# A change to a kernel

A Trainium2 kernel in Tile for eight cores. Each change is traced through the code before it is run; then its result is given, and at the end why.

## The inputs

From the reference program:

~~~python
kernel_name = 'mk_flamingo_gated_d1_seqx_r8_1472a2'
~~~

The reference program's inputs, by name, type and shape, before any split over the cores:

~~~text
x: bfloat16 [4, 256, 256]
ctx_2048: bfloat16 [4, 1601, 256]
g_xattn: bfloat16 [1]
g_ffn: bfloat16 [1]
L0_xattn_Wq: bfloat16 [256, 256]
L0_xattn_bq: bfloat16 [256]
L0_xattn_Wkv: bfloat16 [256, 512]
L0_xattn_bkv: bfloat16 [512]
L0_xattn_Wp: bfloat16 [256, 256]
L0_xattn_bp: bfloat16 [256]
L0_ffn_router_w: bfloat16 [64, 256]
L0_ffn_gate_up_proj: bfloat16 [64, 128, 256]
L0_ffn_down_proj: bfloat16 [64, 256, 64]
L0_ffn_shared_gate_w: bfloat16 [64, 256]
L0_ffn_shared_up_w: bfloat16 [64, 256]
L0_ffn_shared_down_w: bfloat16 [256, 64]
L0_ffn_shared_expert_gate_w: bfloat16 [1, 256]
~~~

## The kernel

This version passes the check below.

~~~python
import math
import concourse.bass as bass
import concourse.tile as tile
from concourse import mybir
f32 = mybir.dt.float32
bf16 = mybir.dt.bfloat16
f16 = mybir.dt.float16
ALU = mybir.AluOpType
ACT = mybir.ActivationFunctionType
AX = mybir.AxisListType
PSUM = bass.MemoryType.PSUM
RG = [list(range(8))]
NCH = 51
QB = 256
NQB = 4
MAGIC = 12582912.0
LN255 = math.log(255.0)
PAD = -30000.0
LEAD = 15
AXES = ("core_a", "core_b", "hbm")
def input_shard_spec():
    return {
        "L0_ffn_gate_up_proj": (AXES, None, None),
        "L0_ffn_down_proj": (AXES, None, None),
    }
def kernel(tc, ins, outs):
    nc = tc.nc
    ET = mybir.EngineType
    from contextlib import ExitStack
    with ExitStack() as es:
        cp = es.enter_context(tc.tile_pool(name="const", bufs=1))
        wk = es.enter_context(tc.tile_pool(name="work", bufs=2))
        pp = es.enter_context(tc.tile_pool(name="ps", bufs=1, space=PSUM))
        with tc.manual_schedule(engines={ET.PE, ET.Activation, ET.DVE, ET.Pool}):
            body(tc, nc, ins, outs, cp, wk, pp)
def body(tc, nc, ins, outs, cp, wk, pp):
    out = outs[0][:, :, :].flatten_outer_dims()
    x = ins["x"][:, :, :].flatten_outer_dims()
    ctx = ins["ctx_2048"][:, :, :].flatten_outer_dims()
    def ps2(shape=(128, 1024), dt=f32):
        return pp.tile(list(shape), dt, tag="mx", name="mx", bufs=2)
    def ps1(shape=(128, 512), dt=f32):
        return pp.tile(list(shape), dt, tag="st", name="st", bufs=3)
    def psa(shape=(128, 512), dt=f32):
        return pp.tile(list(shape), dt, tag="acc", name="acc", bufs=1)
    pid = nc.sync.partition_id()
    wqkv = cp.tile([128, 2, 768], bf16, name="wqkv")
    nc.scalar.dma_start(out=wqkv[:, :, 256:768], in_=ins["L0_xattn_Wkv"][:, :].rearrange("(k p) n -> p k n", p=128))
    bkv = cp.tile([128, 512], bf16, name="bkv")
    nc.vector.memset(bkv[:], 0.0)
    nc.scalar.dma_start(out=bkv[0:1, :], in_=ins["L0_xattn_bkv"][:].unsqueeze(0))
    nc.scalar.dma_start(out=wqkv[:, :, 0:256], in_=ins["L0_xattn_Wq"][:, :].rearrange("(k p) n -> p k n", p=128))
    bqb = cp.tile([128, 256], bf16, name="bqb")
    nc.scalar.dma_start(out=bqb[:], in_=ins["L0_xattn_bq"][:].unsqueeze(0).to_broadcast([128, 256]))
    xt = cp.tile([128, 256], bf16, name="xt")
    nc.sync.dma_start(out=xt[:], in_=x[bass.ds(pid * 128, 128), :])
    cxl = wk.tile([128, 7, 256], bf16, tag="c35", name="cxl", bufs=2)
    cmain = ctx[0:6144, :].rearrange("(i r) f -> r i f", i=6)
    nc.sync.dma_start(out=cxl[:, 6, :], in_=ctx[bass.ds(pid * 19 + 6143, 128), :])
    nc.sync.dma_start(out=cxl[:, 0:2, :], in_=cmain[bass.ds(pid * 128, 128), 0:2, :])
    nc.sync.dma_start(out=cxl[:, 2:6, :], in_=cmain[bass.ds(pid * 128, 128), 2:6, :])
    gts = cp.tile([128, 2, 1], bf16, name="gts")
    nc.sync.dma_start(out=gts[:, 0, :], in_=ins["g_xattn"][:].unsqueeze(0).to_broadcast([128, 1]))
    nc.sync.dma_start(out=gts[:, 1, :], in_=ins["g_ffn"][:].unsqueeze(0).to_broadcast([128, 1]))
    gun = cp.tile([128, 8, 256], bf16, name="gun")
    nc.sync.dma_start(out=gun[:], in_=ins["L0_ffn_gate_up_proj"][:, :, :].rearrange("e n f -> n e f"))
    dn = cp.tile([128, 2, 8, 64], bf16, name="dn")
    for k in range(2):
        nc.sync.dma_start(out=dn[:, k], in_=ins["L0_ffn_down_proj"][:, k * 128:(k + 1) * 128, :].rearrange("e p i -> p e i"))
    wp = cp.tile([32, 8, 256], bf16, name="wp")
    nc.sync.dma_start(out=wp[:], in_=ins["L0_xattn_Wp"][:, :].rearrange("(r p) f -> p r f", p=32))
    bp = cp.tile([1, 256], bf16, name="bp")
    nc.sync.dma_start(out=bp[:], in_=ins["L0_xattn_bp"][:].unsqueeze(0))
    rwn = cp.tile([65, 256], bf16, name="rwn")
    nc.sync.dma_start(out=rwn[0:64, :], in_=ins["L0_ffn_router_w"][:, :])
    nc.sync.dma_start(out=rwn[64:65, :], in_=ins["L0_ffn_shared_expert_gate_w"][:, :])
    sgun = cp.tile([128, 256], bf16, name="sgun")
    nc.sync.dma_start(out=sgun[0:64, :], in_=ins["L0_ffn_shared_gate_w"][:, :])
    nc.sync.dma_start(out=sgun[64:128, :], in_=ins["L0_ffn_shared_up_w"][:, :])
    sdn = cp.tile([128, 2, 64], bf16, name="sdn")
    nc.sync.dma_start(out=sdn[:], in_=ins["L0_ffn_shared_down_w"][:, :].rearrange("(k p) i -> p k i", p=128))
    xm = cp.tile([128, NQB, 256], bf16, name="xm")
    xmv = x.rearrange("(q s) f -> s q f", q=NQB)
    for j in range(4):
        nc.sync.dma_start(out=xm[32 * j:32 * j + 32], in_=xmv[bass.ds(pid * 32, 32), :, :])
    identf = cp.tile([128, 128], f32, name="identf")
    nc.gpsimd.memset(identf[:], 1.0)
    nc.gpsimd.affine_select(out=identf[:], in_=identf[:], compare_op=ALU.is_equal, fill=0.0, base=0, pattern=[[-1, 128]], channel_multiplier=1)
    identb = cp.tile([128, 128], bf16, name="identb")
    nc.gpsimd.tensor_copy(identb[:], identf[:])
    identh = cp.tile([128, 128], f16, name="identh")
    nc.gpsimd.tensor_copy(identh[:], identf[:])
    onesb = cp.tile([128, 128], bf16, name="onesb")
    nc.gpsimd.memset(onesb[:], 1.0)
    chalf = cp.tile([128, 1], f32, name="chalf")
    nc.gpsimd.memset(chalf[:], -0.5)
    cmagic = cp.tile([128, 1], f32, name="cmagic")
    nc.gpsimd.memset(cmagic[:], MAGIC)
    cnmagic = cp.tile([128, 1], f32, name="cnmagic")
    nc.gpsimd.memset(cnmagic[:], -MAGIC)
    onesh = cp.tile([128, 32], f16, name="onesh")
    nc.gpsimd.memset(onesh[:], 1.0)
    c1024 = cp.tile([128, 128], f16, name="c1024")
    nc.gpsimd.memset(c1024[:], 1024.0)
    qaug = cp.tile([128, 8, 2, 4, 32], f16, name="qaug")
    kaug = cp.tile([128, 2, NCH, 32], f16, name="kaug")
    padm = cp.tile([128, 2], f32, name="padm")
    def late_constants():
        nc.gpsimd.memset(qaug[:], 0.0)
        nc.gpsimd.memset(qaug[:, :, :, :, 18:19], 1.0)
        nc.gpsimd.memset(kaug[:], 0.0)
        nc.gpsimd.memset(kaug[:, :, :, 16:18], 1.0)
        nc.gpsimd.memset(padm[:], 0.0)
        nc.gpsimd.affine_select(out=padm[:, 0:1], in_=padm[:, 0:1], compare_op=ALU.is_ge, fill=PAD, base=-1, pattern=[[0, 1]], channel_multiplier=1)
        nc.gpsimd.affine_select(out=padm[:, 1:2], in_=padm[:, 1:2], compare_op=ALU.is_ge, fill=PAD, base=-14, pattern=[[0, 1]], channel_multiplier=1)
        nc.gpsimd.affine_select(out=padm[:, 1:2], in_=padm[:, 1:2], compare_op=ALU.is_ge, fill=PAD, base=18, pattern=[[0, 1]], channel_multiplier=-1)
        for h in range(2):
            nc.gpsimd.tensor_copy(kaug[:, h, 48, 18:19], padm[:, 0:1])
            nc.gpsimd.tensor_copy(kaug[:, h, 50, 18:19], padm[:, 1:2])
    sel = cp.tile([128, 2, 16], f32, name="sel")
    sel1 = cp.tile([128, 2], f32, name="sel1")
    sel4 = cp.tile([128, 32], f32, name="sel4")
    def selectors():
        for j in range(4):
            rows = slice(32 * j, 32 * j + 32)
            for h in range(2):
                nc.gpsimd.tensor_copy(sel[rows, h, :], identf[rows, 32 * j + 16 * h:32 * j + 16 * h + 16])
            nc.gpsimd.tensor_copy(sel1[rows, :], identf[rows, 32 * j:32 * j + 2])
            nc.gpsimd.tensor_copy(sel4[rows, :], identf[rows, 32 * j:32 * j + 32])
    ksend = wk.tile([128, 8, 8, 32], f16, tag="c4", name="ksend", bufs=4)
    vsend = cp.tile([128, 8, 7, 32], f32, name="vsend")
    xT = cp.tile([128, 2, 128], bf16, name="xT")
    cxT = wk.tile([128, 7, 2, 128], bf16, tag="c35", name="cxT", bufs=2)
    s6 = cp.tile([128, 6], f32, name="s6")
    mv = cp.tile([128, 2], f32, name="mv")
    ve = cp.tile([128, 1], f32, name="ve")
    rs4 = cp.tile([128, 1], f32, name="rs4")
    bq4 = cp.tile([128, 256], f32, name="bq4")
    def ctx_tr(c0, c1, eng):
        pt = ps1((128, 4, 2, 128), bf16)
        for c in range(c0, c1):
            for k in range(2):
                nc.tensor.transpose(pt[:, c - c0, k, :], cxl[:, c, k * 128:(k + 1) * 128], identb[:])
        f = nc.scalar.copy if eng == 0 else nc.vector.tensor_copy
        f(cxT[:, c0:c1], pt[:, 0:c1 - c0])
    def kv_proj(dst, c):
        nc.tensor.matmul(dst, lhsT=onesb[:], rhs=bkv[:], start=True, stop=False)
        for k in range(2):
            nc.tensor.matmul(dst, lhsT=cxT[:, c, k, :], rhs=wqkv[:, k, 256:768], start=False, stop=(k == 1))
    def quant(dst, src, g0, n):
        sh = [128, n, 16]
        sc = wk.tile(sh, f32, name=f"qs{n}")
        rc = wk.tile(sh, f32, name=f"qr{n}")
        t1 = wk.tile(sh + [16], f32, name=f"qt{n}")
        s4 = src.rearrange("p n (g d) -> p n g d", d=16)
        nc.vector.tensor_reduce(out=sc[:], in_=s4, axis=AX.X, op=ALU.max, apply_absolute_value=True)
        nc.vector.tensor_scalar(out=sc[:], in0=sc[:], scalar1=1.0 / 127.0, scalar2=1e-8, op0=ALU.mult, op1=ALU.max)
        nc.vector.reciprocal(rc[:], sc[:])
        nc.vector.tensor_tensor(out=t1[:], in0=s4, in1=rc[:].unsqueeze(3).to_broadcast(sh + [16]), op=ALU.mult)
        fl = t1[:].rearrange("p n g d -> p (n g d)")
        nc.scalar.activation(fl, fl, ACT.Identity, bias=cmagic[:])
        yield
        nc.vector.tensor_scalar(out=fl, in0=fl, scalar1=MAGIC - 127.0, scalar2=MAGIC + 127.0, op0=ALU.max, op1=ALU.min)
        for i in range(n):
            nc.vector.scalar_tensor_tensor(
                out=ksend[:, :, g0 + i, :].rearrange("p s (h d) -> p s h d", h=2),
                in0=t1[:, i].rearrange("p (s h) d -> p s h d", h=2), scalar=-MAGIC,
                in1=sc[:, i].rearrange("p (s h) -> p s h", h=2).unsqueeze(3).to_broadcast([128, 8, 2, 16]),
                op0=ALU.add, op1=ALU.mult)
        yield
    nc.vector.bn_stats(s6[:], xt[:])
    nc.vector.bn_aggr(mv[:], s6[:])
    nc.vector.tensor_scalar(out=ve[:], in0=mv[:, 1:2], scalar1=1e-5, scalar2=None, op0=ALU.add)
    nc.gpsimd.tensor_tensor(out=rs4[:], in0=ve[:], in1=chalf[:], op=ALU.pow)
    nc.gpsimd.tensor_scalar(out=rs4[:], in0=rs4[:], scalar1=-0.25, scalar2=0.0, op0=ALU.mult, op1=ALU.add)
    nc.gpsimd.tensor_scalar(out=bq4[:], in0=bqb[:], scalar1=0.25, scalar2=0.0, op0=ALU.mult, op1=ALU.add)
    late_constants()
    def kvpair(cs):
        t = ps2((128, 2, 512))
        for n, c in enumerate(cs):
            kv_proj(t[:, n, :], c)
        return t
    def vout(t, n, c):
        nc.scalar.copy(vsend[:, :, c, :], t[:, n, 256:512].rearrange("p (s m) -> p s m", s=8))
    pt = ps1((128, 4, 2, 128), bf16)
    for k in range(2):
        nc.tensor.transpose(pt[:, 1, k, :], xt[:, k * 128:(k + 1) * 128], identb[:])
    for k in range(2):
        nc.tensor.transpose(pt[:, 0, k, :], cxl[:, 6, k * 128:(k + 1) * 128], identb[:])
    nc.scalar.copy(xT[:], pt[:, 1])
    nc.scalar.copy(cxT[:, 6], pt[:, 0])
    ctx_tr(0, 2, 0)
    ctx_tr(2, 6, 1)
    pcs = psa()
    for k in range(2):
        nc.tensor.matmul(pcs[:, 0:256], lhsT=onesb[:], rhs=wqkv[:, k, 0:256], start=(k == 0), stop=(k == 1))
    csb = cp.tile([128, 256], f32, name="csb")
    nc.scalar.copy(csb[:], pcs[:, 0:256])
    tD = ps2((128, 2, 512))
    for k in range(2):
        nc.tensor.matmul(tD[:, 1, 0:256], lhsT=xT[:, k, :], rhs=wqkv[:, k, 0:256], start=(k == 0), stop=(k == 1))
    kv_proj(tD[:, 0, :], 6)
    kq = cp.tile([128, 2, 256], f32, name="kq")
    nc.vector.scalar_tensor_tensor(out=kq[:, 1, :], in0=csb[:], scalar=mv[:, 0:1], in1=tD[:, 1, 0:256], op0=ALU.mult, op1=ALU.subtract)
    nc.vector.scalar_tensor_tensor(out=kq[:, 1, :], in0=kq[:, 1, :], scalar=rs4[:], in1=bq4[:], op0=ALU.mult, op1=ALU.add)
    nc.scalar.copy(kq[:, 0, :], tD[:, 0, 0:256])
    vout(tD, 0, 6)
    qD = quant(None, kq[:], 6, 2)
    tA = kvpair((0, 1))
    next(qD)
    qA = quant(None, tA[:, :, 0:256], 0, 2)
    next(qA)
    next(qD)
    vout(tA, 0, 0)
    vout(tA, 1, 1)
    tB = kvpair((2, 3))
    qB = quant(None, tB[:, :, 0:256], 2, 2)
    next(qB)
    next(qA)
    vout(tB, 0, 2)
    vout(tB, 1, 3)
    tC = kvpair((4, 5))
    qC = quant(None, tC[:, :, 0:256], 4, 2)
    next(qC)
    next(qB)
    next(qC)
    vout(tC, 0, 4)
    vout(tC, 1, 5)
    recvk = wk.tile([128, 8, 256], f16, tag="c4", name="recvk", bufs=4)
    recvv = cp.tile([128, 8, 224], f32, name="recvv")
    with tc.collective(replica_groups=RG, shared_outs=[recvk[:]], sems=1) as cc:
        inc = cc.remote_dma_broadcast_einops(recvk[:], ksend[:].rearrange("p s c n -> p (s c n)"), remote_sem=cc.sems[0], rearrange="R p (S t) -> S p R t")
        cc.wait_inc(cc.sems[0], inc, acquire=[recvk[:]])
    with tc.collective(replica_groups=RG, shared_outs=[recvv[:]], sems=1) as cc:
        inc = cc.remote_dma_broadcast_einops(recvv[:], vsend[:].rearrange("p s c n -> p (s c n)"), remote_sem=cc.sems[0], rearrange="R p (S t) -> S p R t")
        cc.wait_inc(cc.sems[0], inc, acquire=[recvv[:]])
    selectors()
    rk = recvk[:].rearrange("p r (c h d) -> p r c h d", c=8, h=2)
    KT = [cp.tile([128, 1920], f16, name=f"KT{h}") for h in range(2)]
    QT1 = [cp.tile([128, 1024], f16, name=f"QT1_{h}") for h in range(2)]
    QT2 = [cp.tile([128, 1024], f16, name=f"QT2_{h}") for h in range(2)]
    def k_copy(h, eng, i0, i1):
        for i in range(i0, i1):
            eng(kaug[:, h, 8 * i:8 * i + 8, 0:16], rk[:, :, i, h, :])
    def k_rest(h, eng):
        for c, r in ((48, 0), (49, 7), (50, 6)):
            eng(kaug[:, h, c, 0:16], rk[:, r, 6, h, :])
    def k_tr(h, b, eng):
        pt = ps1((128, 4, 128), f16)
        for i in range(4):
            c = (b * 4 + i) * 4
            nc.tensor.transpose(pt[:, i, :], kaug[:, h, c:c + 4, :].rearrange("p c n -> p (c n)"), identh[:])
        eng(KT[h][:, b * 512:(b + 1) * 512], pt[:].rearrange("p i n -> p (i n)"))
    def k_tr_rest(h, eng):
        pt = ps1((32, 3, 128), f16)
        for i in range(3):
            nc.tensor.transpose(pt[:, i, :], kaug[:, h, 48 + i, :], identh[:])
        eng(KT[h][0:32, 1536:1920], pt[:].rearrange("p i n -> p (i n)"))
    def q_copy(h, eng):
        for rep in range(4):
            eng(qaug[:, :, h, rep, 0:16], rk[:, :, 7, h, :])
    def qtr(dst, t, h):
        nc.tensor.transpose(dst, qaug[:, t, h, :, :].rearrange("p r c -> p (r c)"), identh[:])
    def q_tr(h, t0, n, eng):
        pt = ps1((128, 512), f16)
        for t in range(n):
            qtr(pt[:, t * 128:(t + 1) * 128], t0 + t, h)
        eng(QT1[h][:, t0 * 128:(t0 + n) * 128], pt[:, 0:n * 128])
    V, S, G = nc.vector.tensor_copy, nc.scalar.copy, nc.gpsimd.tensor_copy
    q_copy(0, V)
    k_copy(0, V, 0, 6)
    k_rest(0, S)
    q_tr(0, 0, 2, S)
    k_tr(0, 0, V)
    k_tr(0, 1, S)
    k_tr(0, 2, S)
    k_tr_rest(0, S)
    q_copy(1, S)
    k_copy(1, G, 0, 6)
    k_rest(1, G)
    pmax = cp.tile([128, 2, 8, 8], f32, name="pmax")
    nm = cp.tile([128, 2, 8], f32, name="nm")
    vi = cp.tile([128, NCH, 32], f16, name="vi")
    svb = cp.tile([128, 32], f32, name="svb")
    corr = cp.tile([128, 32], f32, name="corr")
    units = [(qb, h) for qb in range(NQB) for h in range(2)]
    def p1_steps(qb, h):
        lt = lambda j, t: QT1[h][32 * j:32 * j + 32, t * 128:(t + 1) * 128]
        kt = lambda j, a, b: KT[h][32 * j:32 * j + 32, a:b]
        def full(t, g):
            def f():
                two = ps2()
                j0, blk = 2 * (g % 2), g // 2
                for q in range(2):
                    nc.tensor.matmul(two[:, q * 512:(q + 1) * 512], lhsT=lt(j0 + q, t), rhs=kt(j0 + q, blk * 512, (blk + 1) * 512), start=True, stop=True)
                nc.vector.tensor_reduce(out=pmax[:, h, t, g:g + 1], in_=two[:], axis=AX.X, op=ALU.max)
            return f
        def rest():
            two = ps2((128, 2, 512))
            ts = slice(2 * qb, 2 * qb + 2)
            for i in range(2):
                nc.tensor.matmul(two[:, i, 0:275], lhsT=lt(0, 2 * qb + i), rhs=kt(0, 1536, 1811), start=True, stop=True)
            nc.vector.tensor_reduce(out=pmax[:, h, ts, 6], in_=two[:, :, 0:275], axis=AX.X, op=ALU.max)
            nc.vector.tensor_reduce(out=nm[:, h, ts], in_=pmax[:, h, ts, 0:7], axis=AX.X, op=ALU.max, negate=True)
            nb4 = nm[:, h, ts].unsqueeze(2).to_broadcast([128, 2, 4])
            nc.vector.tensor_scalar(out=qaug[:, ts, h, :, 16], in0=nb4, scalar1=LN255, scalar2=None, op0=ALU.add)
            nc.vector.scalar_tensor_tensor(out=qaug[:, ts, h, :, 17], in0=nb4, scalar=LN255, in1=qaug[:, ts, h, :, 16], op0=ALU.add, op1=ALU.subtract)
        return [full(2 * qb + g // 6, g % 6) for g in range(12)] + [rest]
    def qt2(qb, h):
        pt = ps1((128, 256), f16)
        for t2 in range(2):
            qtr(pt[:, t2 * 128:(t2 + 1) * 128], 2 * qb + t2, h)
        nc.scalar.copy(QT2[h][:, qb * QB:(qb + 1) * QB], pt[:])
    lo = [(((0, 2 * b), (0, 2 * b + 1)), ((1, 2 * b), (1, 2 * b + 1))) for b in range(6)]
    hi = [(((2, 2 * b), (2, 2 * b + 1)), ((3, 2 * b), (3, 2 * b + 1))) for b in range(6)]
    last = (((0, 12), (0, 13)), ((0, 14),))
    cid = lambda j, i: 4 * i + j if i < 12 else 36 + i
    accS = {}
    orecvs = {}
    ust = {}
    def st_fill(u, k, prs):
        qb, h = units[u]
        d = ust[(u, k)] = {"chunks": [cid(j, i) for pr in prs for (j, i) in pr]}
        n = len(d["chunks"]) * 256
        E = d["E"] = wk.tile([128, 1024], f16, name="E", bufs=5)
        off = 0
        dsts = []
        for pr in prs:
            dst = ps1()
            for q, (j, i) in enumerate(pr):
                nc.tensor.matmul(dst[:, q * 256:(q + 1) * 256], lhsT=KT[h][32 * j:32 * j + 32, i * 128:(i + 1) * 128], rhs=QT2[h][32 * j:32 * j + 32, qb * QB:(qb + 1) * QB], start=True, stop=True)
            m = len(pr) * 256
            nc.scalar.activation(E[:, off:off + m], dst[:, 0:m], ACT.Exp)
            off += m
        R = d["R"] = wk.tile([128, 1024], f16, name="R", bufs=4)
        nc.gpsimd.tensor_scalar(out=R[:, 0:n], in0=E[:, 0:n], scalar1=1.0, scalar2=1024.0, op0=ALU.mult, op1=ALU.add)
    def accmm(u, k):
        if u not in accS:
            accS[u] = [psa(), None]
        acc = accS[u][0]
        d = ust[(u, k)]
        for which in range(2):
            src, col = (d["E"], 256) if which == 0 else (d["R"], 0)
            for q, c in enumerate(d["chunks"]):
                g = q if which == 0 else q % 2
                nc.tensor.matmul(acc[32 * g:32 * g + 32, col:col + 256], lhsT=onesh[:] if which == 0 else vi[:, c, :], rhs=src[:, q * 256:(q + 1) * 256], start=(k == 0 and which == 0), stop=True, skip_group_check=True)
    def acc_out(u):
        a = wk.tile([128, 512], f32, name=f"accS{units[u][1]}", bufs=1)
        nc.scalar.copy(a[:, 256:512], accS[u][0][:, 256:512])
        nc.scalar.copy(a[0:64, 0:256], accS[u][0][0:64, 0:256])
        accS[u][1] = a
    def finish(qb):
        po = ps1()
        for t in range(2):
            for h in range(2):
                a = accS[2 * qb + h][1]
                nc.tensor.matmul(po[:, t * 32 + h * 16:t * 32 + h * 16 + 16], lhsT=a[0:64, t * 128:(t + 1) * 128], rhs=sel[0:64, h, :], start=True, stop=True)
                nc.tensor.matmul(po[:, 64 + 4 * t + 2 * h:66 + 4 * t + 2 * h], lhsT=a[:, 256 + t * 128:256 + (t + 1) * 128], rhs=sel4[:, 0:2], start=True, stop=True)
        r4 = wk.tile([128, 4, 2], f32, name="r4")
        nc.vector.reciprocal(r4[:], po[:, 64:72].rearrange("p (g o) -> p g o", o=2))
        nc.vector.tensor_scalar(out=r4[:], in0=r4[:], scalar1=1e-8, scalar2=None, op0=ALU.max)
        pn = wk.tile([128, 2, 32], f32, name="pn")
        nc.vector.tensor_tensor(out=pn[:], in0=po[:, 0:64].rearrange("p (t n) -> p t n", t=2), in1=corr[:].unsqueeze(1).to_broadcast([128, 2, 32]), op=ALU.subtract)
        nc.vector.tensor_tensor(out=pn[:], in0=pn[:], in1=svb[:].unsqueeze(1).to_broadcast([128, 2, 32]), op=ALU.mult)
        pg = pn[:].rearrange("p t (h d) -> p (t h) d", h=2)
        nc.vector.tensor_tensor(out=pg, in0=pg, in1=r4[:, :, 0:1].to_broadcast([128, 4, 16]), op=ALU.mult)
        yield
        pt = ps1()
        for t in range(2):
            nc.tensor.transpose(pt[0:32, t * 128:(t + 1) * 128], pn[:, t, :], identf[:])
        pay = wk.tile([32, 256], bf16, name="pay", bufs=4)
        nc.scalar.copy(pay[:], pt[0:32, 0:256])
        yield
        orecv = wk.tile([32, 8, 32], bf16, name="orecv", bufs=4)
        with tc.collective(replica_groups=RG, shared_outs=[orecv[:]], sems=1) as cc:
            inc = cc.remote_dma_broadcast_einops(orecv[:], pay[:], remote_sem=cc.sems[0], rearrange="R p (S t) -> S p R t")
            cc.wait_inc(cc.sems[0], inc, acquire=[orecv[:]])
        orecvs[qb] = orecv
    tg = cp.tile([128, 2], f32, name="tg")
    hg = cp.tile([128, 1], f32, name="hg")
    wsend = cp.tile([128, 3072], bf16, name="wsend")
    wall = cp.tile([128, 8, 3072], bf16, name="wall")
    rwT = cp.tile([128, 2, 65], f32, name="rwT")
    sgT = cp.tile([128, 2, 128], bf16, name="sgT")
    sdT = cp.tile([64, 256], bf16, name="sdT")
    vfl = recvv[:].rearrange("p r n -> p (r n)")
    def v_scale():
        vm = cp.tile([128, 32], f32, name="vm")
        nc.vector.tensor_reduce(out=vm[:], in_=vfl.rearrange("p (c n) -> p n c", n=32), axis=AX.X, op=ALU.max, apply_absolute_value=True)
        yield
        yield
        pv = ps1()
        nc.tensor.transpose(pv[0:32, 0:128], vm[:], identf[:])
        vmx = cp.tile([32, 1], f32, name="vmx")
        nc.vector.tensor_reduce(out=vmx[:], in_=pv[0:32, 0:128], axis=AX.X, op=ALU.max)
        vmb = cp.tile([32, 128], f32, name="vmb")
        nc.vector.tensor_scalar(out=vmb[:], in0=identf[0:32, :], scalar1=0.0, scalar2=vmx[:], op0=ALU.mult, op1=ALU.add)
        yield
        pv2 = ps1()
        nc.tensor.matmul(pv2[:, 0:32], lhsT=vmb[:], rhs=identf[0:32, 0:32], start=True, stop=True)
        nc.vector.tensor_scalar(out=svb[:], in0=pv2[:, 0:32], scalar1=1.0 / 127.0, scalar2=1e-8, op0=ALU.mult, op1=ALU.max)
        rvb = cp.tile([128, 32], f32, name="rvb")
        nc.vector.reciprocal(rvb[:], svb[:])
        nc.gpsimd.tensor_tensor(out=vfl.rearrange("p (c n) -> p c n", n=32), in0=vfl.rearrange("p (c n) -> p c n", n=32), in1=rvb[:].unsqueeze(1).to_broadcast([128, 56, 32]), op=ALU.mult)
        yield
        yield
        yield
        yield
        nc.scalar.activation(vfl, vfl, ACT.Identity, bias=cmagic[:])
        vq = wk.tile([128, 8, 7, 32], f16, tag="c35", name="vq", bufs=2)
        vqf = vq[:].rearrange("p r c n -> p (r c n)")
        nc.scalar.activation(vqf, vfl, ACT.Identity, bias=cnmagic[:])
        yield
        yield
        yield
        for i in range(6):
            nc.vector.tensor_scalar(out=vi[:, 8 * i:8 * i + 8, :], in0=vq[:, :, i, :], scalar1=-127.0, scalar2=127.0, op0=ALU.max, op1=ALU.min)
        for c, r in ((48, 0), (49, 7), (50, 6)):
            nc.vector.tensor_scalar(out=vi[:, c, :], in0=vq[:, r, 6, :], scalar1=-127.0, scalar2=127.0, op0=ALU.max, op1=ALU.min)
        yield
        pv = ps1()
        for c in range(NCH):
            nc.tensor.matmul(pv[:, 0:32], lhsT=c1024[:], rhs=vi[:, c, :], start=(c == 0), stop=(c == NCH - 1))
        nc.scalar.copy(corr[:], pv[:, 0:32])
    def w_gu(k):
        pt = ps1((128, 8, 128), bf16)
        for e in range(8):
            nc.tensor.transpose(pt[:, e, :], gun[:, e, k * 128:(k + 1) * 128], identb[:])
        for gu in range(2):
            nc.scalar.copy(wsend[:, gu * 1024 + k * 512:gu * 1024 + (k + 1) * 512].rearrange("p (e i) -> p e i", e=8), pt[:, :, gu * 64:(gu + 1) * 64])
    def w_dn():
        pt = ps1((128, 4, 2, 128), bf16)
        for p in range(4):
            for k in range(2):
                nc.tensor.transpose(pt[:, p, k, :], dn[:, k, 2 * p:2 * p + 2, :].rearrange("p e i -> p (e i)"), identb[:])
        nc.scalar.copy(wsend[:, 2048:3072], pt[:].rearrange("p q k n -> p (q k n)"))
    def w_gather():
        with tc.collective(replica_groups=RG, shared_outs=[wall[:]], sems=1) as cc:
            inc = cc.remote_dma_broadcast_einops(wall[:], wsend[:], remote_sem=cc.sems[0], repeat="R p f -> S p R f")
            cc.wait_inc(cc.sems[0], inc, acquire=[wall[:]])
    def w_small():
        pt = ps1((128, 1024), bf16)
        for k in range(2):
            nc.tensor.transpose(pt[:, k * 66:k * 66 + 65], rwn[:, k * 128:(k + 1) * 128], identb[0:65, 0:65])
            nc.tensor.transpose(pt[:, 256 + k * 128:256 + (k + 1) * 128], sgun[:, k * 128:(k + 1) * 128], identb[:])
            nc.tensor.transpose(pt[0:64, 512 + k * 128:512 + (k + 1) * 128], sdn[:, k, :], identb[:])
        nc.scalar.copy(rwT[:], pt[:, 0:132].rearrange("p (k n) -> p k n", k=2)[:, :, 0:65])
        nc.scalar.copy(sgT[:].rearrange("p k n -> p (k n)"), pt[:, 256:512])
        nc.scalar.copy(sdT[:], pt[0:64, 512:768])
        nc.scalar.activation(tg[:].unsqueeze(2), gts[:], ACT.Tanh)
        nc.scalar.mul(hg[:], tg[:, 1:2], 0.5)
    def tail(qb):
        orecv = orecvs[qb]
        tt = lambda shape, dt, name, bufs=2: wk.tile(shape, dt, name=name, bufs=bufs)
        po = ps1()
        nc.tensor.matmul(po[:, 0:256], lhsT=onesb[0:1, :], rhs=bp[:], start=True, stop=False, skip_group_check=True)
        for r in range(8):
            for j in range(4):
                nc.tensor.matmul(po[32 * j:32 * j + 32, 0:256], lhsT=orecv[:, r, :], rhs=wp[:, r, :], start=False, stop=(r == 7), skip_group_check=True)
        x1 = tt([128, 256], f32, "x1")
        nc.vector.scalar_tensor_tensor(out=x1[:], in0=po[:, 0:256], scalar=tg[:, 0:1], in1=xm[:, qb, :], op0=ALU.mult, op1=ALU.add)
        s6 = tt([128, 6], f32, "ts6")
        nc.vector.bn_stats(s6[:], x1[:])
        m2 = tt([128, 2], f32, "tm2")
        nc.vector.bn_aggr(m2[:], s6[:])
        v2 = tt([128, 1], f32, "tv2")
        nc.vector.tensor_scalar(out=v2[:], in0=m2[:, 1:2], scalar1=1e-5, scalar2=None, op0=ALU.add)
        r2 = tt([128, 1], f32, "tr2")
        nc.gpsimd.tensor_tensor(out=r2[:], in0=v2[:], in1=chalf[:], op=ALU.pow)
        yield
        hh = tt([128, 256], f32, "hh")
        nc.vector.tensor_scalar(out=hh[:], in0=x1[:], scalar1=m2[:, 0:1], scalar2=r2[:], op0=ALU.subtract, op1=ALU.mult)
        yield
        ph = ps1()
        for k in range(2):
            nc.tensor.transpose(ph[:, k * 128:(k + 1) * 128], hh[:, k * 128:(k + 1) * 128], identf[:])
        hT = tt([128, 2, 128], f32, "hT")
        hTb = tt([128, 2, 128], bf16, "hTb")
        nc.scalar.copy(hTb[:].rearrange("p k n -> p (k n)"), ph[:, 0:256])
        nc.scalar.copy(hT[:].rearrange("p k n -> p (k n)"), ph[:, 0:256])
        yield
        th = wk.tile([128, 2, 512], f32, tag="c4", name="th", bufs=4)
        gu_ps = {}
        def gate_up(par):
            t = gu_ps[par] = ps2((128, 2, 512))
            for gu in range(2):
                for k in range(2):
                    w0 = gu * 1024 + k * 512
                    for j in range(4):
                        nc.tensor.matmul(t[32 * j:32 * j + 32, gu, :], lhsT=hTb[:, k, 0:32], rhs=wall[:, 2 * j + par, w0:w0 + 512], start=(k == 0), stop=(k == 1), skip_group_check=True)
            nc.scalar.activation(th[:, par, :], t[:, 0, :], ACT.Tanh, scale=0.5)
        def gated(par):
            t = gu_ps[par]
            nc.vector.scalar_tensor_tensor(out=th[:, par, :], in0=th[:, par, :], scalar=1.0, in1=t[:, 0, :], op0=ALU.add, op1=ALU.mult)
            nc.vector.tensor_tensor(out=th[:, par, :], in0=th[:, par, :], in1=t[:, 1, :], op=ALU.mult)
        pl = ps1()
        for k in range(2):
            nc.tensor.matmul(pl[:, 0:65], lhsT=hT[:, k, :], rhs=rwT[:, k, :], start=(k == 0), stop=(k == 1))
        for k in range(2):
            nc.tensor.matmul(pl[:, 128:256], lhsT=hTb[:, k, :], rhs=sgT[:, k, :], start=(k == 0), stop=(k == 1))
        lg = tt([128, 256], f32, "lg")
        nc.scalar.copy(lg[:, 0:65], pl[:, 0:65])
        nc.scalar.copy(lg[:, 128:256], pl[:, 128:256])
        gate_up(0)
        t8 = tt([128, 8], f32, "t8")
        nc.vector.max(t8[:], lg[:, 0:64])
        lr = tt([128, 64], f32, "lr")
        nc.vector.match_replace(lr[:], t8[:], lg[:, 0:64], -1e30)
        nmx = tt([128, 1], f32, "nmx")
        nc.vector.tensor_scalar(out=nmx[:], in0=t8[:, 0:1], scalar1=-1.0, scalar2=None, op0=ALU.mult)
        gated(0)
        yield
        gate_up(1)
        ea = tt([128, 64], f32, "ea")
        eb = tt([128, 64], f32, "eb")
        sg = tt([128, 1], f32, "sg")
        ths = tt([128, 64], f32, "ths")
        nc.scalar.activation(ea[:], lg[:, 0:64], ACT.Exp, bias=nmx[:])
        nc.scalar.activation(eb[:], lr[:], ACT.Exp, bias=nmx[:])
        nc.scalar.activation(sg[:], lg[:, 64:65], ACT.Tanh, scale=0.5)
        nc.scalar.activation(ths[:], lg[:, 128:192], ACT.Tanh, scale=0.5)
        gated(1)
        cm = tt([128, 64], f32, "cm")
        cs = tt([128, 1], f32, "cs")
        nc.vector.scalar_tensor_tensor(out=cm[:], in0=ea[:], scalar=1.0, in1=eb[:], op0=ALU.mult, op1=ALU.subtract, accum_out=cs[:])
        nc.vector.reciprocal(cs[:], cs[:])
        cw = tt([128, 16], f32, "cw")
        for j in range(4):
            rows = slice(32 * j, 32 * j + 32)
            nc.vector.tensor_scalar(out=cw[rows, :], in0=cm[rows, 16 * j:16 * j + 16], scalar1=cs[rows, :], scalar2=hg[rows, :], op0=ALU.mult, op1=ALU.mult)
        act = tt([128, 1024], bf16, "act")
        def weigh(hf, eng):
            eng.tensor_tensor(out=act[:, hf * 512:(hf + 1) * 512].rearrange("p (e i) -> p e i", e=8), in0=th[:, hf, :].rearrange("p (e i) -> p e i", e=8), in1=cw[:, hf * 8:hf * 8 + 8].unsqueeze(2).to_broadcast([128, 8, 64]), op=ALU.mult)
        weigh(0, nc.vector)
        weigh(1, nc.vector)
        nc.gpsimd.tensor_scalar(out=sg[:], in0=sg[:], scalar1=0.5, scalar2=0.5, op0=ALU.mult, op1=ALU.add)
        nc.vector.tensor_tensor(out=sg[:], in0=sg[:], in1=hg[:], op=ALU.mult)
        nc.vector.scalar_tensor_tensor(out=ths[:], in0=ths[:], scalar=1.0, in1=lg[:, 128:192], op0=ALU.add, op1=ALU.mult)
        acts = tt([128, 64], bf16, "acts")
        nc.vector.scalar_tensor_tensor(out=acts[:], in0=ths[:], scalar=sg[:], in1=lg[:, 192:256], op0=ALU.mult, op1=ALU.mult)
        yield
        aT = tt([128, 8, 128], bf16, "aT")
        asT = tt([64, 128], bf16, "asT")
        aTf = aT[:].rearrange("p b n -> p (b n)")
        def act_tr(hf, eng):
            pa = ps1((128, 512), bf16)
            for b in range(4):
                nc.tensor.transpose(pa[:, b * 128:(b + 1) * 128], act[:, (hf * 4 + b) * 128:(hf * 4 + b + 1) * 128], identb[:])
            eng(aTf[:, hf * 512:(hf + 1) * 512], pa[:])
        act_tr(0, nc.scalar.copy)
        yield
        act_tr(1, nc.vector.tensor_copy)
        pas = ps1((128, 128), bf16)
        nc.tensor.transpose(pas[0:64, :], acts[:], identb[:])
        nc.scalar.copy(asT[:], pas[0:64, :])
        yield
        y = ps1()
        for b in range(8):
            for j in range(4):
                w0 = 2048 + (b % 4) * 256
                nc.tensor.matmul(y[32 * j:32 * j + 32, 0:256], lhsT=aT[:, b, 32 * j:32 * j + 32], rhs=wall[:, 2 * j + b // 4, w0:w0 + 256], start=(b == 0), stop=(b == 7), skip_group_check=True)
        nc.tensor.matmul(y[0:32, 0:256], lhsT=asT[:, 0:32], rhs=sdT[:], start=False, stop=True, skip_group_check=True)
        ysb = tt([128, 256], f32, "ysb")
        nc.scalar.copy(ysb[:], y[:, 0:256])
        yield
        pf = ps1()
        nc.tensor.matmul(pf[0:32, 0:256], lhsT=sel4[:], rhs=ysb[:], start=True, stop=True)
        yo = tt([32, 256], bf16, "yo", 2)
        nc.vector.tensor_tensor(out=yo[:], in0=pf[0:32, 0:256], in1=x1[0:32, :], op=ALU.add)
        every = wk.tile([32, 8, 256], bf16, tag="c4", name="every", bufs=4)
        with tc.collective(replica_groups=RG, shared_outs=[every[:]], sems=1) as cc:
            inc = cc.remote_dma_broadcast_einops(every[:], yo[:], remote_sem=cc.sems[0], repeat="R p f -> S p R f")
            cc.wait_inc(cc.sems[0], inc, acquire=[every[:]])
        nc.sync.dma_start(out=out[qb * QB:(qb + 1) * QB, :].rearrange("(r p) f -> p r f", p=32), in_=every[:])
    p1 = []
    for u, (qb, h) in enumerate(units):
        sts = p1_steps(qb, h)
        p1 += [(f, u if k == 12 else None) for k, f in enumerate(sts)]
    ready = {}
    def run_p1(i):
        if i < len(p1):
            p1[i][0]()
            if p1[i][1] is not None:
                ready[p1[i][1]] = i
    jobs = []
    def run_jobs():
        for g in list(jobs):
            if next(g, 1) == 1:
                jobs.remove(g)
    def block(qb):
        yield from finish(qb)
        for _ in range(3):
            yield
        if qb < 3:
            while tails_open[0] <= qb:
                yield
        yield from tail(qb)
    def seq(*fs):
        for f in fs:
            f()
            yield
    tails_open = [0]
    jobs.append(v_scale())
    jobs.append(seq(
        lambda: q_tr(1, 0, 2, S), lambda: k_tr(1, 0, S), lambda: k_tr(1, 1, S), lambda: (k_tr(1, 2, S), k_tr_rest(1, S)),
        lambda: q_tr(0, 2, 3, S), lambda: q_tr(1, 2, 3, S), lambda: q_tr(0, 5, 3, S), lambda: q_tr(1, 5, 3, S),
        lambda: w_gu(0), lambda: w_gu(1), w_dn, w_gather, w_small))
    for i in range(LEAD):
        run_p1(i)
        run_jobs()
        if 0 in ready and ready[0] == i - 1:
            qt2(*units[0])
    NS = 13 * 8
    for s in range(NS + 3):
        i = s + LEAD
        u, k = divmod(s, 13)
        for w in ready:
            if w > 0 and ready[w] == i - 2:
                qt2(*units[w])
        if s < NS:
            if k == 0:
                los, his = list(lo), list(hi)
            if k == 12:
                prs = last
            else:
                want = his if (i % 13) % 2 == 0 else los
                prs = (want or his or los).pop(0)
            st_fill(u, k, prs)
        run_p1(i)
        if s >= 3:
            u3, k3 = divmod(s - 3, 13)
            accmm(u3, k3)
            if k3 == 12:
                acc_out(u3)
                if u3 % 2 == 1:
                    jobs.append(block(u3 // 2))
        if i >= len(p1) and (i - len(p1)) % 4 == 0:
            tails_open[0] += 1
        run_jobs()
    tails_open[0] = 4
    while jobs:
        run_jobs()
~~~

## The check

Each version is built for the chip and then run in the instruction-level simulator with its race detector on. The run must end, and the outputs must be finite and agree with the reference within bounds. A version can fail by a data race, a semaphore race, a deadlock, NaN or inf, wrong values, a read of memory that it has not written, or a refusal by the build. The simulator fills memory that was never written with NaN and refuses most reads of bytes that still belong to an earlier tile. Tile gives a tile its slot at its first write; tiles of one tag take their slots in the order in which the code first writes them, while other ready work may be reordered; a deadlock over slots is found when the kernel is built. The race detector takes semaphore waits and drains, with what follows from them, as order. Queue order serves between TensorE's matmuls and transposes, except in the row-tile case below; on another engine it does not order a compute instruction's write after an earlier compute instruction's read, whatever the distance. It also counts as data races, when nothing orders them, two engines on one PSUM bank and 32-partition quadrant, reads included; two matmuls from different row tiles of one tiling mode into one bank and quadrant; and two Pool instructions in which different Q7 cores both read or both write the same 16 partitions, the cores being counted from each operand's start partition. A wait on an engine's compute instruction covers its earlier compute instructions. Most reads of SBUF or PSUM bytes last written under another tensor's name are refused, padding included.

## Change 1, to the kernel above

~~~diff
--- before.py
+++ after.py
@@ -117,15 +117,17 @@
         for h in range(2):
             nc.gpsimd.tensor_copy(kaug[:, h, 48, 18:19], padm[:, 0:1])
             nc.gpsimd.tensor_copy(kaug[:, h, 50, 18:19], padm[:, 1:2])
-    sel = cp.tile([128, 2, 16], f32, name="sel")
-    sel1 = cp.tile([128, 2], f32, name="sel1")
-    sel4 = cp.tile([128, 32], f32, name="sel4")
+    sel = cp.tile([128, 2, 18], f32, name="sel")
+    sel4 = cp.tile([128, 32], bf16, name="sel4")
     def selectors():
+        nc.gpsimd.memset(sel[:], 0.0)
         for j in range(4):
             rows = slice(32 * j, 32 * j + 32)
             for h in range(2):
-                nc.gpsimd.tensor_copy(sel[rows, h, :], identf[rows, 32 * j + 16 * h:32 * j + 16 * h + 16])
-            nc.gpsimd.tensor_copy(sel1[rows, :], identf[rows, 32 * j:32 * j + 2])
+                if j < 2:
+                    nc.gpsimd.tensor_copy(sel[rows, h, 0:16], identf[rows, 32 * j + 16 * h:32 * j + 16 * h + 16])
+                else:
+                    nc.gpsimd.tensor_copy(sel[rows, h, 14 + j:15 + j], identf[rows, 32 * j:32 * j + 1])
             nc.gpsimd.tensor_copy(sel4[rows, :], identf[rows, 32 * j:32 * j + 32])
     ksend = wk.tile([128, 8, 8, 32], f16, tag="c4", name="ksend", bufs=4)
     vsend = cp.tile([128, 8, 7, 32], f32, name="vsend")
@@ -339,37 +341,41 @@
             accS[u] = [psa(), None]
         acc = accS[u][0]
         d = ust[(u, k)]
-        for which in range(2):
-            src, col = (d["E"], 256) if which == 0 else (d["R"], 0)
-            for q, c in enumerate(d["chunks"]):
-                g = q if which == 0 else q % 2
-                nc.tensor.matmul(acc[32 * g:32 * g + 32, col:col + 256], lhsT=onesh[:] if which == 0 else vi[:, c, :], rhs=src[:, q * 256:(q + 1) * 256], start=(k == 0 and which == 0), stop=True, skip_group_check=True)
+        n = len(d["chunks"])
+        def av(q):
+            g = q % 2
+            nc.tensor.matmul(acc[32 * g:32 * g + 32, 0:256], lhsT=vi[:, d["chunks"][q], :], rhs=d["R"][:, q * 256:(q + 1) * 256], start=(k == 0 and q < 2), stop=True, skip_group_check=True)
+        def sm(q):
+            g = 3 if q == 3 else 2
+            nc.tensor.matmul(acc[32 * g:32 * g + 32, 0:256], lhsT=onesh[:], rhs=d["E"][:, q * 256:(q + 1) * 256], start=(k == 0 and q in (0, 3)), stop=True, skip_group_check=True)
+        for f, q in ((sm, 0), (av, 0), (av, 1), (sm, 1), (av, 2), (av, 3), (sm, 2), (sm, 3)):
+            if q < n:
+                f(q)
     def acc_out(u):
-        a = wk.tile([128, 512], f32, name=f"accS{units[u][1]}", bufs=1)
-        nc.scalar.copy(a[:, 256:512], accS[u][0][:, 256:512])
-        nc.scalar.copy(a[0:64, 0:256], accS[u][0][0:64, 0:256])
+        a = wk.tile([128, 256], f32, name=f"accS{units[u][1]}", bufs=2)
+        nc.scalar.copy(a[:], accS[u][0][:, 0:256])
         accS[u][1] = a
     def finish(qb):
-        po = ps1()
+        po = ps1((128, 4, 18))
         for t in range(2):
             for h in range(2):
-                a = accS[2 * qb + h][1]
-                nc.tensor.matmul(po[:, t * 32 + h * 16:t * 32 + h * 16 + 16], lhsT=a[0:64, t * 128:(t + 1) * 128], rhs=sel[0:64, h, :], start=True, stop=True)
-                nc.tensor.matmul(po[:, 64 + 4 * t + 2 * h:66 + 4 * t + 2 * h], lhsT=a[:, 256 + t * 128:256 + (t + 1) * 128], rhs=sel4[:, 0:2], start=True, stop=True)
-        r4 = wk.tile([128, 4, 2], f32, name="r4")
-        nc.vector.reciprocal(r4[:], po[:, 64:72].rearrange("p (g o) -> p g o", o=2))
+                nc.tensor.matmul(po[:, 2 * t + h, :], lhsT=accS[2 * qb + h][1][:, t * 128:(t + 1) * 128], rhs=sel[:, h, :], start=True, stop=True)
+        r4 = wk.tile([128, 4, 1], f32, name="r4")
+        nc.vector.tensor_reduce(out=r4[:, :, 0], in_=po[:, :, 16:18], axis=AX.X, op=ALU.add)
+        nc.vector.reciprocal(r4[:], r4[:])
         nc.vector.tensor_scalar(out=r4[:], in0=r4[:], scalar1=1e-8, scalar2=None, op0=ALU.max)
         pn = wk.tile([128, 2, 32], f32, name="pn")
-        nc.vector.tensor_tensor(out=pn[:], in0=po[:, 0:64].rearrange("p (t n) -> p t n", t=2), in1=corr[:].unsqueeze(1).to_broadcast([128, 2, 32]), op=ALU.subtract)
-        nc.vector.tensor_tensor(out=pn[:], in0=pn[:], in1=svb[:].unsqueeze(1).to_broadcast([128, 2, 32]), op=ALU.mult)
         pg = pn[:].rearrange("p t (h d) -> p (t h) d", h=2)
-        nc.vector.tensor_tensor(out=pg, in0=pg, in1=r4[:, :, 0:1].to_broadcast([128, 4, 16]), op=ALU.mult)
+        nc.vector.tensor_tensor(out=pg.rearrange("p (t h) d -> p t h d", h=2), in0=po[:, :, 0:16].rearrange("p (t h) d -> p t h d", h=2), in1=corr[:].rearrange("p (h d) -> p h d", h=2).unsqueeze(1).to_broadcast([128, 2, 2, 16]), op=ALU.subtract)
+        nc.vector.tensor_tensor(out=pg, in0=pg, in1=r4[:].to_broadcast([128, 4, 16]), op=ALU.mult)
         yield
         pt = ps1()
         for t in range(2):
             nc.tensor.transpose(pt[0:32, t * 128:(t + 1) * 128], pn[:, t, :], identf[:])
         pay = wk.tile([32, 256], bf16, name="pay", bufs=4)
         nc.scalar.copy(pay[:], pt[0:32, 0:256])
+        yield
+        yield
         yield
         orecv = wk.tile([32, 8, 32], bf16, name="orecv", bufs=4)
         with tc.collective(replica_groups=RG, shared_outs=[orecv[:]], sems=1) as cc:
@@ -421,7 +427,8 @@
         pv = ps1()
         for c in range(NCH):
             nc.tensor.matmul(pv[:, 0:32], lhsT=c1024[:], rhs=vi[:, c, :], start=(c == 0), stop=(c == NCH - 1))
-        nc.scalar.copy(corr[:], pv[:, 0:32])
+        nc.vector.tensor_tensor(out=corr[:], in0=pv[:, 0:32], in1=svb[:], op=ALU.mult)
+        nc.vector.tensor_tensor(out=sel[:, :, 0:16], in0=sel[:, :, 0:16], in1=svb[:].rearrange("p (h d) -> p h d", h=2), op=ALU.mult)
     def w_gu(k):
         pt = ps1((128, 8, 128), bf16)
         for e in range(8):
@@ -463,10 +470,9 @@
         nc.vector.bn_stats(s6[:], x1[:])
         m2 = tt([128, 2], f32, "tm2")
         nc.vector.bn_aggr(m2[:], s6[:])
-        v2 = tt([128, 1], f32, "tv2")
-        nc.vector.tensor_scalar(out=v2[:], in0=m2[:, 1:2], scalar1=1e-5, scalar2=None, op0=ALU.add)
         r2 = tt([128, 1], f32, "tr2")
-        nc.gpsimd.tensor_tensor(out=r2[:], in0=v2[:], in1=chalf[:], op=ALU.pow)
+        nc.vector.tensor_scalar(out=r2[:], in0=m2[:, 1:2], scalar1=1e-5, scalar2=None, op0=ALU.add)
+        nc.gpsimd.tensor_tensor(out=r2[:], in0=r2[:], in1=chalf[:], op=ALU.pow)
         yield
         hh = tt([128, 256], f32, "hh")
         nc.vector.tensor_scalar(out=hh[:], in0=x1[:], scalar1=m2[:, 0:1], scalar2=r2[:], op0=ALU.subtract, op1=ALU.mult)
@@ -477,18 +483,21 @@
         hT = tt([128, 2, 128], f32, "hT")
         hTb = tt([128, 2, 128], bf16, "hTb")
         nc.scalar.copy(hTb[:].rearrange("p k n -> p (k n)"), ph[:, 0:256])
-        nc.scalar.copy(hT[:].rearrange("p k n -> p (k n)"), ph[:, 0:256])
+        nc.vector.tensor_copy(hT[:].rearrange("p k n -> p (k n)"), ph[:, 0:256])
         yield
         th = wk.tile([128, 2, 512], f32, tag="c4", name="th", bufs=4)
         gu_ps = {}
-        def gate_up(par):
+        def tanh(par):
+            nc.scalar.activation(th[:, par, :], gu_ps[par][:, 0, :], ACT.Tanh, scale=0.5)
+        def gate_up(par, act=True):
             t = gu_ps[par] = ps2((128, 2, 512))
             for gu in range(2):
                 for k in range(2):
                     w0 = gu * 1024 + k * 512
                     for j in range(4):
                         nc.tensor.matmul(t[32 * j:32 * j + 32, gu, :], lhsT=hTb[:, k, 0:32], rhs=wall[:, 2 * j + par, w0:w0 + 512], start=(k == 0), stop=(k == 1), skip_group_check=True)
-            nc.scalar.activation(th[:, par, :], t[:, 0, :], ACT.Tanh, scale=0.5)
+            if act:
+                tanh(par)
         def gated(par):
             t = gu_ps[par]
             nc.vector.scalar_tensor_tensor(out=th[:, par, :], in0=th[:, par, :], scalar=1.0, in1=t[:, 0, :], op0=ALU.add, op1=ALU.mult)
@@ -508,9 +517,8 @@
         nc.vector.match_replace(lr[:], t8[:], lg[:, 0:64], -1e30)
         nmx = tt([128, 1], f32, "nmx")
         nc.vector.tensor_scalar(out=nmx[:], in0=t8[:, 0:1], scalar1=-1.0, scalar2=None, op0=ALU.mult)
-        gated(0)
-        yield
-        gate_up(1)
+        yield
+        gate_up(1, False)
         ea = tt([128, 64], f32, "ea")
         eb = tt([128, 64], f32, "eb")
         sg = tt([128, 1], f32, "sg")
@@ -519,7 +527,8 @@
         nc.scalar.activation(eb[:], lr[:], ACT.Exp, bias=nmx[:])
         nc.scalar.activation(sg[:], lg[:, 64:65], ACT.Tanh, scale=0.5)
         nc.scalar.activation(ths[:], lg[:, 128:192], ACT.Tanh, scale=0.5)
-        gated(1)
+        tanh(1)
+        gated(0)
         cm = tt([128, 64], f32, "cm")
         cs = tt([128, 1], f32, "cs")
         nc.vector.scalar_tensor_tensor(out=cm[:], in0=ea[:], scalar=1.0, in1=eb[:], op0=ALU.mult, op1=ALU.subtract, accum_out=cs[:])
@@ -531,14 +540,17 @@
         act = tt([128, 1024], bf16, "act")
         def weigh(hf, eng):
             eng.tensor_tensor(out=act[:, hf * 512:(hf + 1) * 512].rearrange("p (e i) -> p e i", e=8), in0=th[:, hf, :].rearrange("p (e i) -> p e i", e=8), in1=cw[:, hf * 8:hf * 8 + 8].unsqueeze(2).to_broadcast([128, 8, 64]), op=ALU.mult)
-        weigh(0, nc.vector)
+        weigh(0, nc.gpsimd)
+        nc.gpsimd.tensor_scalar(out=sg[:], in0=sg[:], scalar1=0.5, scalar2=0.5, op0=ALU.mult, op1=ALU.add)
+        gated(1)
         weigh(1, nc.vector)
-        nc.gpsimd.tensor_scalar(out=sg[:], in0=sg[:], scalar1=0.5, scalar2=0.5, op0=ALU.mult, op1=ALU.add)
         nc.vector.tensor_tensor(out=sg[:], in0=sg[:], in1=hg[:], op=ALU.mult)
         nc.vector.scalar_tensor_tensor(out=ths[:], in0=ths[:], scalar=1.0, in1=lg[:, 128:192], op0=ALU.add, op1=ALU.mult)
         acts = tt([128, 64], bf16, "acts")
         nc.vector.scalar_tensor_tensor(out=acts[:], in0=ths[:], scalar=sg[:], in1=lg[:, 192:256], op0=ALU.mult, op1=ALU.mult)
         yield
+        if qb < 3:
+            yield
         aT = tt([128, 8, 128], bf16, "aT")
         asT = tt([64, 128], bf16, "asT")
         aTf = aT[:].rearrange("p b n -> p (b n)")
@@ -560,13 +572,16 @@
                 w0 = 2048 + (b % 4) * 256
                 nc.tensor.matmul(y[32 * j:32 * j + 32, 0:256], lhsT=aT[:, b, 32 * j:32 * j + 32], rhs=wall[:, 2 * j + b // 4, w0:w0 + 256], start=(b == 0), stop=(b == 7), skip_group_check=True)
         nc.tensor.matmul(y[0:32, 0:256], lhsT=asT[:, 0:32], rhs=sdT[:], start=False, stop=True, skip_group_check=True)
-        ysb = tt([128, 256], f32, "ysb")
+        ysb = tt([128, 256], bf16, "ysb")
         nc.scalar.copy(ysb[:], y[:, 0:256])
         yield
         pf = ps1()
         nc.tensor.matmul(pf[0:32, 0:256], lhsT=sel4[:], rhs=ysb[:], start=True, stop=True)
         yo = tt([32, 256], bf16, "yo", 2)
         nc.vector.tensor_tensor(out=yo[:], in0=pf[0:32, 0:256], in1=x1[0:32, :], op=ALU.add)
+        yield
+        yield
+        yield
         every = wk.tile([32, 8, 256], bf16, tag="c4", name="every", bufs=4)
         with tc.collective(replica_groups=RG, shared_outs=[every[:]], sems=1) as cc:
             inc = cc.remote_dma_broadcast_einops(every[:], yo[:], remote_sem=cc.sems[0], repeat="R p f -> S p R f")
~~~

### Trace

1. Hunks in order.
   - Selectors: `sel` becomes [128,2,18] with a memset, `sel1` goes, `sel4` becomes bf16.
   - `accmm`: everything goes to columns 0:256, AV in quadrants 0/1, sums in 2/3.
   - `acc_out`: one 256-column copy, with `bufs=2`.
   - `finish`: `po` is [128,4,18], one matmul per (t,h), a reduce of columns 16:18, and two more yields before `orecv`.
   - `v_scale`: `corr` and `sel` are multiplied by `svb`.
   - Tail: `v2` is folded into `r2`; the `hT` copy moves to DVE; `gated(0)` moves after `gate_up(1, False)`; `weigh(0)` moves to Pool.
   - Tail, continued: a yield `if qb < 3` is added before `aT`, `ysb` becomes bf16, and three yields come before `every`.

2. Selectors. For j=2, `14 + j` gives column 16 from identf column 64. For j=3 it gives column 17 from identf column 96. Columns 0:16 keep rows 0..63. No remaining line names `sel1`. The memset covers all 128 partitions, while the copies start at 32j, so different Q7 cores write the same bytes. The Trainium skill says Pool program order does not order those cores. This is a tracked write-after-write on one tile, for which Tile generates semaphores; a small doubt stays.

3. `accmm`, k=0, n=4. Starts fall on sm(0) in quadrant 2, av(0) in 0, av(1) in 1 and sm(3) in 3. The Trainium skill's PSUM page gives the clear as bank × written quadrant, so none of the four starts wipes another. sm(1), sm(2), av(2) and av(3) accumulate. A middle k has no start. At k=12, n=3, so sm(3) is skipped. All four quadrants were written at k=0, so the [128,256] copy reads only written data. All operands span K=128, hence one row tile.

4. `finish`. Column 16 carries the quadrant 2 sum and column 17 the quadrant 3 sum; the reduce adds them, giving the old denominator. Could the four `start=True` groups in one bank spoil each other? Each is complete in one matmul and nothing accumulates later, so only bits are cleared. Each DVE op reads only one PSUM operand. The views are [128,2,2,16] on both sides, legal.

5. Scaling. `svb` is equal on all partitions, because `vmb` is constant along its free dimension. Then (a·sel·svb − corr·svb) equals the old (a·sel − corr)·svb. `v_scale` ends within the 15 LEAD trips (11 yields), and the first `finish` comes at s=28, i=43. Columns 16:18 stay unscaled. The values agree apart from fp32 rounding. `ysb` in bf16 meets a bf16 `sel4`, so the dtypes match; the rounding is about that of the bf16 output.

6. Tail PSUM. `gu_ps[0]` is now held over a yield on tag `mx` with two slots. Does p1 compete? `len(p1)` is 8·13 = 104, and tail 0 opens at i=104, so no p1 tile is written after that. A tail holds two `mx` tiles only in its own stage 4, and `gated(0)` on DVE needs only the earlier gate_up(0) and tanh(0). Tails are at least four trips apart, so these stages do not meet. No cycle here.

7. The extra yields against two-slot tiles. Stages of a tail with qb<3, counted by yields:
   - 0: x1, r2
   - 1: hh
   - 2: hT
   - 3: gate_up(0)
   - 4: gate_up(1) to acts
   - 5: empty, the new `if qb < 3` yield
   - 6: act_tr(0)
   - 7: act_tr(1)
   - 8: y, ysb
   - 9: pf and yo
   - 12: every

   Formerly yo was in stage 8.

8. Start trips. `tails_open` rises at i=104, 108 and 112, before `run_jobs()`. block(0) was appended at i=43, block(1) at i=69 and block(2) at i=95. block(2) runs finish at 95, 96, 97, 98 and 99, yields through 101, and stands in the `while` from 102. So tails 0, 1 and 2 begin at i=104, 108 and 112. The loop reaches i=121, so all three starts occur.

9. Is `x1` live too long? It is `tt([128, 256], f32, "x1")`, with two slots. x1 of tail 0 is first written at 104 and last read by `in1=x1[0:32, :]` in yo. x1 of tail 1 is written at 108 and read last at 117. x1 of tail 2 is written at 112 and needs a slot.
   - Before the change, tail 0's yo fell at 104+8 = 112. `for g in list(jobs)` runs block 0 before block 2, so that read preceded the third write by one place in the list.
   - After the change, yo falls at 104+9 = 113, one trip after the third write.

10. Can the order bend? Both the third x1 write and tail 0's yo are `nc.vector` instructions, and DVE is listed in `tc.manual_schedule(engines=...)`, taken as keeping code order on that engine. The third x1 waits for a slot. Slot 0 is released only after tail 0's yo, which stands behind that write on DVE. Slot 1 is released only after tail 1's yo, still later. Nothing frees a third slot, so DVE waits on itself. How `manual_schedule` is implemented is not printed; were DVE reorderable, yo could slip ahead.

11. Remaining tags. `yo` (two slots) is written at 113, 117 and 121, with tail 0's collective at 116, which is in time. `c4` has four slots: th at 107, 111 and 115, `every` at 116, 120 and 124; ksend, recvk and th 0 are done by then. `orecv` has four slots for four blocks. `accS0/1` take 2×1 KiB each in place of 1×2 KiB. `r2` in place on Pool is a plain chain.

12. Weighing. Arithmetic, PSUM bits and operands hold; the Pool memset is a small doubt. The certain fault, under code order on DVE, is the slot cycle on `x1`: three live tiles in two slots, because the yield `if qb < 3` delays yo past tail 2's start. The build is expected to find this deadlock before anything is simulated.

Verdict before the run: it deadlocks (chance of passing: 7 in 100).

### Result

The version deadlocked.

~~~text
concourse.bass_interp.DeadlockException: Deadlock detected!
Tile x1_3311 (needed by I-3312, InstTensorScalarPtr from kernel.py::468) is waiting for a slot of tag 'x1' (without tag= or offset=, a tile's tag is its name) of pool 'work' (bufs=2); all of that tag's slots are held by x1_2838, x1_3049.
If the tiles on a line above must be live at the same time, raise bufs= for their tag or give some of them another tag.
Core 0, ins I-3314, InstBNStats from kernel.py::470 deadlocked waiting for instruction I-3312, InstTensorScalarPtr from kernel.py::468 to complete in instruction I-3314
Core 0, ins I-3316, InstBNStatsAggregate from kernel.py::472 deadlocked waiting for instruction I-3314, InstBNStats from kernel.py::470 to complete in instruction I-3316
Core 0, ins I-3318, InstTensorScalarPtr from kernel.py::474 deadlocked waiting for instruction I-3316, InstBNStatsAggregate from kernel.py::472 to complete in instruction I-3318
Core 0, ins I-3319, InstTensorTensor from kernel.py::475 deadlocked waiting for instruction I-3318, InstTensorScalarPtr from kernel.py::474 to complete in instruction I-3319
Core 0, ins I-3330, InstTensorScalarPtr from kernel.py::338 deadlocked waiting for instruction I-3319, InstTensorTensor from kernel.py::475 to start in instruction I-3330
Core 0, ins I-3342, InstTensorTensor from kernel.py::581 deadlocked waiting for instruction I-3318, InstTensorScalarPtr from kernel.py::474 to start in instruction I-3342
Core 0, ins I-3344, InstTensorScalarPtr from kernel.py::478 deadlocked waiting for instruction I-3319, InstTensorTensor from kernel.py::475 to complete in instruction I-3344
Core 0, ins I-3344, InstTensorScalarPtr from kernel.py::478 deadlocked waiting for instruction I-3312, InstTensorScalarPtr from kernel.py::468 to complete in instruction I-3344
Core 0, ins I-3344, InstTensorScalarPtr from kernel.py::478 deadlocked waiting for instruction I-3316, InstBNStatsAggregate from kernel.py::472 to complete in instruction I-3344
[cut]
~~~

## Trying a fix

Steps 9 and 10 found it: I-3312 (line 468) is tail 2's `x1`; x1_2838 and x1_3049 belong to tails 0 and 1. I-3342 (line 581), tail 0's `yo`, stands behind it on DVE. A third slot is needed and keeps the new yield.

~~~diff
--- before.py
+++ after.py
@@ -465,5 +465,5 @@
             for j in range(4):
                 nc.tensor.matmul(po[32 * j:32 * j + 32, 0:256], lhsT=orecv[:, r, :], rhs=wp[:, r, :], start=False, stop=(r == 7), skip_group_check=True)
-        x1 = tt([128, 256], f32, "x1")
+        x1 = tt([128, 256], f32, "x1", 3)
         nc.vector.scalar_tensor_tensor(out=x1[:], in0=po[:, 0:256], scalar=tg[:, 0:1], in1=xm[:, qb, :], op0=ALU.mult, op1=ALU.add)
         s6 = tt([128, 6], f32, "ts6")
~~~

Three slots hold tails 0, 1 and 2; tail 3 writes `x1` at trip 128, after tail 0's `yo` at 113. No other two-slot tail tile lives beyond four trips. The slot costs 1 KiB per partition, which the bf16 `ysb` gave back over its two slots. What the build hid remains: the overlapping Pool writes of `sel` and the rounding of `ysb`, both judged small risks. Chance of passing: 88 in 100.

The patched version passed the check.

The run confirms that `x1` was the only tag short of a slot and that the check finds nothing behind it: the overlapping Pool writes of `sel` and the bf16 `ysb` pass too. The patched version was not run on a chip. The patch cures the fault. It keeps every line of the change and its overlap, and gives up 1 KiB per partition. The trips after 121 are those of the closing `while jobs:` loop.

## Why change 1 failed

The rule comes from the code and the message: a write that needs a slot must not precede, on an engine that keeps code order, the read that frees it.

Before the change, both fell in trip 112, where `for g in list(jobs)` ran block 0 before block 2. Only that list order protected the two slots, with no trip to spare. One more `yield` before tail 0's `yo` add was enough to close the cycle.

On a chip. The build stops while the instructions are being ordered, so no program exists and nothing reaches a chip.

The trace in hindsight. The forecast was right. Steps 7 to 10 decided it: stage 9, trip 113 against 112, two slots, and DVE order. Step 9 is false in "preceded the third write by one place in the list": at trip 112 the list holds blocks 0, 1 and 2, so it is two places; the conclusion stands.

Step 10 rested partly on a guess about `manual_schedule`, which is not printed. The message bears it out: the `yo` add waits for an instruction of the later tail to start. The Pool memset doubt in step 2 is also in the patched version, which leaves `selectors` alone and passed the check.

To carry over. When a yield is added inside interleaved job generators, recount for each tile that lives across the yields which trip holds its last read and which trip holds the write that reuses its slot, and compare their order on the engine that keeps code order.
